# A change to a kernel

A Trainium2 kernel in Tile. Each change is traced through the code before it is run; then its result is given, and at the end why.

## The kernel

This version passes the check below. Parts that the changes do not touch are left out, as marked.

~~~python
from contextlib import ExitStack
import concourse.bass as bass
import concourse.tile as tile
from concourse import mybir
from concourse.masks import make_identity
from concourse._compat import with_exitstack
FP = mybir.dt.float32
BF = mybir.dt.bfloat16
F8 = mybir.dt.float8e4
U8 = mybir.dt.uint8
U32 = mybir.dt.uint32
AF = mybir.ActivationFunctionType
ALU = mybir.AluOpType
AX = mybir.AxisListType
PSUM = bass.MemoryType.PSUM
P = 128
MAGIC = 12582912.0
NEG = -1.0e30
LN_EPS = 1e-5
Q_EPS = 1e-5
@with_exitstack
def flamingo_kernel(
# ... lines 23 to 47 left out
):
    nc = tc.nc
    B, S, D = x.shape
    M = mem.shape[1]
    E = wgT.shape[0]
    F = w1.shape[2]
    NT = S // P
    NK = D // P
    NM = M // P
    NF = F // P
    NH = 16
    HD = D // NH
    CAP = S // E
    HALF = 512
    def pool(stack, name, bufs=1, side=None, space=None):
        kw = {"name": name, "bufs": bufs}
        if side is not None:
            kw["side"] = side
        if space is not None:
            kw["space"] = space
        return stack.enter_context(tc.tile_pool(**kw))
    const = pool(ctx, "const")
    xpool = pool(ctx, "xres")
    ident = const.tile([P, P], FP, tag="ident", name="ident")
    make_identity(nc, ident)
    ident_bf = const.tile([P, P], BF, tag="ident_bf", name="ident_bf")
    nc.vector.tensor_copy(ident_bf, ident)
    ones = const.tile([P, P], FP, tag="ones", name="ones")
    nc.gpsimd.memset(ones, 1.0)
    magic = const.tile([P, 1], FP, tag="magic", name="magic")
    nc.gpsimd.memset(magic, MAGIC)
    iota_e = const.tile([P, E], FP, tag="iota_e", name="iota_e")
# ... lines 80 to 82 left out
    for b in range(B):
        xt = xpool.tile([P, NT, D], FP, tag=f"x{b}", name=f"x{b}")
        xs.append(xt)
    gates = const.tile([P, 4], FP, tag="gates", name="gates")
    graw = const.tile([P, 4], FP, tag="graw", name="graw")
# ... lines 88 to 91 left out
    rT = const.tile([P, NK, E], FP, tag="rT", name="rT")
    nc.gpsimd.dma_start(out=rT, in_=routerT.rearrange("(k p) e -> p k e", p=P))
    bq_t = const.tile([P, NK], FP, tag="bq", name="bq_t")
    nc.gpsimd.dma_start(out=bq_t, in_=bq)
    bk_t = const.tile([P, NK], FP, tag="bk", name="bk_t")
    nc.gpsimd.dma_start(out=bk_t, in_=bk)
    bv_t = const.tile([P, NK], FP, tag="bv", name="bv_t")
    nc.gpsimd.dma_start(out=bv_t, in_=bv)
    bo_t = const.tile([P, D], FP, tag="bo", name="bo_t")
    nc.gpsimd.dma_start(out=bo_t, in_=bo.to_broadcast([P, D]))
    b1_t = const.tile([P, E, NF], FP, tag="b1", name="b1_t")
    nc.gpsimd.dma_start(out=b1_t, in_=b1)
    eps_c = const.tile([P, 1], FP, tag="eps_c", name="eps_c")
# ... lines 105 to 107 left out
    def ln_part(b, j, tag):
        if j == 0:
            mv_of[b] = stat.tile([P, NT, 2], FP, tag="mv", name=f"mv_{tag}_{b}", bufs=6)
        bn = stat.tile([P, 6], FP, tag="bn", name=f"bn_{tag}_{b}_{j}")
        nc.vector.bn_stats(bn, xs[b][:, j, :])
        nc.vector.bn_aggr(mv_of[b][:, j, :], bn)
    def tables(var, w, tag):
        lv = stat.tile([P, w], FP, tag=f"lv{w}", name=f"lv_{tag}")
        nc.scalar.activation(lv, var, AF.Ln, bias=eps_c)
        r0 = stat.tile([P, w], FP, tag=f"r0{w}", name=f"r0_{tag}", bufs=4)
        nc.scalar.activation(r0, lv, AF.Exp, scale=-0.5)
        return r0
    def newton(var, r0, w, tag, eng):
        ve = stat.tile([P, w], FP, tag=f"ve{w}", name=f"ve_{tag}")
        eng.tensor_scalar(ve, var, LN_EPS, None, ALU.add)
        q1 = stat.tile([P, w], FP, tag=f"q1{w}", name=f"q1_{tag}")
        q2 = stat.tile([P, w], FP, tag=f"q2{w}", name=f"q2_{tag}")
        rstd = stat.tile([P, w], FP, tag=f"rstd{w}", name=f"rstd_{tag}", bufs=6)
        if w == 1:
            eng.tensor_scalar(q1, r0, r0, ve, ALU.mult, ALU.mult)
        else:
            q0 = stat.tile([P, w], FP, tag=f"q0{w}", name=f"q0_{tag}")
# ... lines 130 to 133 left out
        return rstd
    def rsqrt(var, w, tag, eng):
        return newton(var, tables(var, w, tag), w, tag, eng)
    def ln_stats(b, tag, eng):
        mv = mv_of.pop(b)
        return mv[:, :, 0], rsqrt(mv[:, :, 1], NT, f"{tag}_{b}", eng)
    def normalise(dst, b, j, mean, rstd):
        nc.vector.tensor_scalar(
            dst, xs[b][:, j, :], mean, rstd, ALU.subtract, ALU.mult
        )
    def evacuate(i, dst, src):
        if i % 2:
            nc.vector.tensor_copy(dst, src)
        else:
            nc.scalar.copy(dst, src)
    ET = mybir.EngineType
    NQ = B * NT
    NS = NQ + E - 1
    RW = 2 * D + 4
    ROOM = NQ * P
# ... lines 154 to 159 left out
    wmean = sortp.tile([P, 3, E], FP, tag="wmean", name="wmean")
    oh_all = sortp.tile([P, NQ, E], BF, tag="oh_all", name="oh_all")
    rank_all = sortp.tile([P, NQ], FP, tag="rank_all", name="rank_all")
    ws_all = sortp.tile([P, 2, NS], FP, tag="ws_all", name="ws_all")
    widx = sortp.tile([P, NS], U32, tag="widx", name="widx")
    ridx = sortp.tile([P, NS], U32, tag="ridx", name="ridx")
    pos = const.tile([P, NQ], U32, tag="pos", name="pos")
    earlier = sortp.tile([P, P], BF, tag="earlier", name="earlier")
# ... lines 168 to 172 left out
    ones_b = sortp.tile([P, P], BF, tag="ones_b", name="ones_b")
    nc.gpsimd.memset(ones_b, 1.0)
    room_e = sortp.tile([P, E], FP, tag="room_e", name="room_e")
    for e in range(E):
        nc.gpsimd.memset(room_e[:, e : e + 1], float(e * ROOM))
    lane = sortp.tile([P, 1], FP, tag="lane", name="lane")
# ... lines 179 to 182 left out
    cnt = sortp.tile([P, E], FP, tag="cnt", name="cnt")
    first = sortp.tile([P, NS], FP, tag="first", name="first")
# ... lines 185 to 188 left out
    first_lane = sortp.tile([P, NS], FP, tag="first_lane", name="first_lane")
# ... lines 190 to 193 left out
    upto = sortp.tile([P, E, E], FP, tag="upto", name="upto")
# ... lines 195 to 197 left out
    eps_t = sortp.tile([P, 1], FP, tag="eps", name="eps_t")
    nc.vector.memset(eps_t, LN_EPS)
    def place_of(n):
        return (n // NT + 1) % B, n % NT
    back_of = {}
    def fetch_row(back, b, j):
        t = ((b - 1) % B) * NT + j
        nc.gpsimd.indirect_dma_start(
            out=back, out_offset=None, in_=y_d[:, :],
            in_offset=bass.IndirectOffsetOnAxis(ap=pos[:, t : t + 1], axis=0),
        )
        back_of[b, j] = back
    def add_row(b, j, eng):
        xt = xs[b][:, j, :]
        eng.tensor_tensor(xt, xt, back_of.pop((b, j)), ALU.add)
    row_stats = {}
    def row_0(j):
        add_row(0, j, nc.vector)
        bn = stat.tile([P, 6], FP, tag="bn", name=f"bn_r_{j}")
        nc.vector.bn_stats(bn, xs[0][:, j, :])
        mv = stat.tile([P, 2], FP, tag="mv1", name=f"mv_r_{j}", bufs=4)
        nc.vector.bn_aggr(mv, bn)
        row_stats[j] = mv, tables(mv[:, 1:2], 1, f"r_{j}")
# ... lines 221 to 225 left out
    w3_all = w3p.tile([P, 4, NK * D], FP, tag="w3", name="w3_all")
    def ln_tile(n, tag):
        b, j = place_of(n)
        bn = sst.tile([P, 6], FP, tag="bn", name=f"bn_{tag}_{n}")
        nc.vector.bn_stats(bn, xs[b][:, j, :])
        mv = sst.tile([P, 2], FP, tag="mv1", name=f"mv_{tag}_{n}")
        nc.vector.bn_aggr(mv, bn)
        ve = sst.tile([P, 1], FP, tag="ve1", name=f"ve_{tag}_{n}")
        nc.vector.tensor_scalar(ve, mv[:, 1:2], LN_EPS, None, ALU.add)
        lv = sst.tile([P, 1], FP, tag="lv1", name=f"lv_{tag}_{n}")
        nc.scalar.activation(lv, mv[:, 1:2], AF.Ln, bias=eps_t)
        r0 = sst.tile([P, 1], FP, tag="r01", name=f"r0_{tag}_{n}")
        nc.scalar.activation(r0, lv, AF.Exp, scale=-0.5)
        q0 = sst.tile([P, 1], FP, tag="q01", name=f"q0_{tag}_{n}")
        nc.vector.tensor_scalar(q0, r0, r0, ve, ALU.mult, ALU.mult)
        q1 = sst.tile([P, 1], FP, tag="q11", name=f"q1_{tag}_{n}")
        nc.vector.tensor_scalar(q1, q0, -0.5, 1.5, ALU.mult, ALU.add)
        rstd = sst.tile([P, 1], FP, tag=f"rs1{tag}", name=f"rstd_{tag}_{n}", bufs=4)
        nc.vector.tensor_scalar(rstd, q1, r0, None, ALU.mult)
        return mv, rstd
    def normalise_tile(dst, n, mv, rstd):
        b, j = place_of(n)
        nc.vector.tensor_scalar(
            dst, xs[b][:, j, :], mv[:, 0:1], rstd, ALU.subtract, ALU.mult
        )
    with ExitStack() as st:
# ... lines 252 to 259 left out
        scale0 = 1.0 / float(D) ** 0.5
        mem_of, raw_of, asum_of, xn_of, xnT_of, pr_of, prT_of, s_of = (
            {}, {}, {}, {}, {}, {}, {}, {}
        )
        oh_sum = None
        proj = {}
        def load_x(p):
            b = place_of(p * NT)[0]
            nc.sync.dma_start(out=xs[b], in_=x[b].rearrange("(t p) d -> p t d", p=P))
        def load_memT(p):
            b = place_of(p * NT)[0]
            t = (memc if p % 2 else memp).tile(
                [P, NK, M], FP, tag="memT", name=f"memT_{b}", bufs=1
            )
            nc.sync.dma_start(out=t, in_=memT[b].rearrange("(k p) m -> p k m", p=P))
            mk8 = wk.tile([P, M], U8, tag="mk8", name=f"mk8_{b}", bufs=1)
            nc.sync.dma_start(out=mk8, in_=mask[b : b + 1, :].to_broadcast([P, M]))
            mem_of[p] = [t, None, mk8, None, None]
        def load_first():
# ... lines 279 to 282 left out
            mk8 = wk.tile([P, M], U8, tag="mk8", name=f"mk8_{b}", bufs=1)
            nc.scalar.dma_start(out=mk8, in_=mask[b : b + 1, :].to_broadcast([P, M]))
            t = memp.tile([P, NK, M], FP, tag="memT", name=f"memT_{b}", bufs=1)
            m = memp.tile([P, NM, D], FP, tag="mem", name=f"mem_{b}")
            nc.sync.dma_start(out=xs[b][:, 0, :], in_=x_0[:, 0, :])
            for h in range(M // HALF):
                for k in range(0, NK, 2):
                    nc.sync.dma_start(
                        out=t[:, k : k + 2, bass.ts(h, HALF)],
                        in_=memT_0[:, k : k + 2, bass.ts(h, HALF)],
                    )
                nc.sync.dma_start(
                    out=xs[b][:, 1 + 2 * h : min(3 + 2 * h, NT), :],
                    in_=x_0[:, 1 + 2 * h : min(3 + 2 * h, NT), :],
                )
            for c in range(0, NM, 4):
                nc.sync.dma_start(out=m[:, c : c + 4, :], in_=mem_0[:, c : c + 4, :])
            mem_of[0] = [t, m, mk8, None, None]
        def load_mem(p):
            b = place_of(p * NT)[0]
            t = memp.tile([P, NM, D], FP, tag="mem", name=f"mem_{b}")
            nc.sync.dma_start(out=t, in_=mem[b].rearrange("(c p) d -> p c d", p=P))
            mem_of[p][1] = t
        def set_mask(p):
            mk8 = mem_of[p][2]
            bias = wk.tile([P, M], FP, tag="mbias", name=f"mbias_{p}")
            if p == 0:
                nc.vector.tensor_scalar(bias, mk8, -1.0, -NEG / scale0, ALU.add, ALU.mult)
            else:
                nc.scalar.activation(
                    bias, mk8, AF.Copy, scale=-NEG / scale0, bias=NEG / scale0
                )
            mem_of[p][3] = bias
        def set_valid(p):
            valid = sst.tile([P, 1], FP, tag="valid", name=f"valid_{p}")
            gv = sst.tile([P, 1], FP, tag="gv", name=f"gv_{p}")
            if p == 0:
                nc.vector.tensor_reduce(valid, mem_of[p][2], AX.X, ALU.max)
            else:
                junk = rawp.tile([P, NK * D], BF, tag="junk", name=f"junk_mk_{p}", bufs=1)
                nc.scalar.activation(junk[:, 0:M], mem_of[p][2], AF.Abs, accum_out=valid)
            nc.vector.tensor_scalar(gv, valid, 1.0, gate_x0, ALU.min, ALU.mult)
            mem_of[p][4] = gv
        def weight_load(q, eng=nc.sync):
            if q >= NWT:
                name, w = (("k", WkT), ("v", WvT), ("q", WqT), ("o", WoT))[q - NWT]
                t = w3_all[:, q % 4, :].rearrange("p (k o) -> p k o", k=NK)
                nc.sync.dma_start(out=t, in_=w.rearrange("(k p) o -> p k o", p=P))
                proj[name] = t
                return
            e, k = divmod(q, 3)
            raw = w3_all[:, q % 4, :]
            eng.dma_start(
                out=raw.rearrange("p (c f) -> p c f", c=NK),
                in_=(wgT, wuT, wdT)[k][e].rearrange("(c p) f -> p c f", p=P),
            )
            raw_of[q] = raw
        def weight_sum(q):
            asum = sst.tile([P, 1], FP, tag="asum", name=f"asum_{q}")
            junk = rawp.tile([P, NK * D], BF, tag="junk", name=f"junk_{q}", bufs=1)
            nc.scalar.activation(junk, raw_of[q], AF.Abs, accum_out=asum)
            asum_of[q] = asum
        def weight_scale(q):
            e, k = divmod(q, 3)
            tot = ps_1.tile([P, 512], FP, tag="tot", name=f"tot_{q}")
            nc.tensor.matmul(
                tot[:, 0:1], lhsT=ones, rhs=asum_of.pop(q), start=True, stop=True
            )
            m = wmean[:, k, e : e + 1]
            nc.vector.tensor_scalar(
                m, tot[:, 0:1], 1.0 / (D * D), Q_EPS, ALU.mult, ALU.max
            )
            sw = sst.tile([P, 1], FP, tag="sw", name=f"sw_{q}")
            nc.vector.reciprocal(sw, m)
            raw = raw_of[q]
            nc.vector.tensor_scalar(raw, raw, sw, 1.0, ALU.mult, ALU.min)
            nc.vector.tensor_scalar(raw, raw, -1.0, MAGIC, ALU.max, ALU.add)
        def weight_store(q):
            e, k = divmod(q, 3)
            t = rawp.tile([P, NK * D], F8, tag="tern", name=f"t_{q}", bufs=3)
            nc.scalar.activation(t, raw_of.pop(q), AF.Copy, bias=-MAGIC, saturate=False)
            nc.scalar.dma_start(
                out=tern_d[bass.ts(e, P), bass.ts(k, NK * D)], in_=t.bitcast(U8)
            )
        def prepare(n):
            mv, rstd = ln_tile(n, "a")
            xn = wk.tile([P, D], FP, tag="xn", name=f"a_xn_{n}")
            normalise_tile(xn, n, mv, rstd)
            xn_of[n] = xn
        def turn_x(n):
            xn = xn_of.pop(n)
            tp = ps_1.tile([P, NK, P], FP, tag="tpx", name=f"a_tp_{n}")
            for k in range(NK):
                nc.tensor.transpose(tp[:, k, :], xn[:, bass.ts(k, P)], ident)
            xnT = wk.tile([P, NK, P], FP, tag="xnT", name=f"a_xnT_{n}")
            nc.scalar.copy(xnT, tp)
            xnT_of[n] = xnT
        def scores(n):
            xnT, memT_t = xnT_of.pop(n), mem_of[n // NT][0]
            s_ps = ps_s.tile([P, M], FP, tag="s", name=f"a_s_{n}")
            for h in range(M // HALF):
                for k in range(NK):
                    nc.tensor.matmul(
                        s_ps[:, bass.ts(h, HALF)], lhsT=xnT[:, k, :],
                        rhs=memT_t[:, k, bass.ts(h, HALF)],
                        start=(k == 0), stop=(k == NK - 1),
                    )
            s_of[n] = s_ps
        def softmax(n):
            bias = mem_of[n // NT][3]
            pr = wk.tile([P, M], FP, tag="pr", name=f"a_pr_{n}")
            mx = sst.tile([P, 1], FP, tag="mx", name=f"a_mx_{n}")
            nc.vector.tensor_tensor_reduce(
                out=pr, in0=s_of.pop(n), in1=bias, scale=scale0, scalar=-3.0e38,
                op0=ALU.add, op1=ALU.max, accum_out=mx,
            )
            nmx = sst.tile([P, 1], FP, tag="nmx", name=f"a_nmx_{n}")
            nc.vector.tensor_scalar(nmx, mx, -1.0, None, ALU.mult)
            rs = sst.tile([P, 1], FP, tag="rs", name=f"a_rs_{n}")
            nc.scalar.activation(pr, pr, AF.Exp, bias=nmx, accum_out=rs)
            pr_of[n] = pr, rs
        def turn_p(n):
            pr = pr_of[n][0]
            prT = wk.tile([P, NM, P], FP, tag="prT", name=f"a_prT_{n}")
            for h in range(NM // 4):
                tp = ps_p.tile([P, 4, P], FP, tag="tp", name=f"a_tp2_{n}_{h}")
                for c in range(4):
                    nc.tensor.transpose(tp[:, c, :], pr[:, bass.ts(h * 4 + c, P)], ident)
                nc.scalar.copy(prT[:, bass.ts(h, 4), :], tp)
            prT_of[n] = prT
        def readout(n, between=None):
            prT, mem_t = prT_of.pop(n), mem_of[n // NT][1]
            o_ps = ps_1.tile([P, D], FP, tag="o", name=f"a_o_{n}")
            for c in range(NM):
                nc.tensor.matmul(
                    o_ps, lhsT=prT[:, c, :], rhs=mem_t[:, c, :],
                    start=(c == 0), stop=(c == NM - 1),
                )
                if between is not None:
                    between(c)
            return o_ps
        def finish(n, o_ps):
            b, j = place_of(n)
            rr = sst.tile([P, 1], FP, tag="rr", name=f"a_rr_{n}")
            nc.vector.reciprocal(rr, pr_of.pop(n)[1])
            co = sst.tile([P, 1], FP, tag="co", name=f"a_co_{n}")
            nc.vector.tensor_tensor(co, rr, mem_of[n // NT][4], ALU.mult)
            nc.vector.scalar_tensor_tensor(
                xs[b][:, j, :], o_ps, co, xs[b][:, j, :], ALU.mult, ALU.add
            )
        def early_keys(ps, h, ks=range(NK)):
            for k in ks:
                nc.tensor.matmul(
                    ps[:, bass.ts(h, HALF)], lhsT=proj["k"][:, k, 0:P],
                    rhs=mem_of[B - 1][0][:, k, bass.ts(h, HALF)],
                    start=(k == 0), stop=(k == NK - 1),
                )
        route_of = {}
        def route_1(n):
            mv, rstd = ln_tile(n, "b")
            xn = wk.tile([P, D], FP, tag="bxn", name=f"b_xn_{n}")
            normalise_tile(xn, n, mv, rstd)
            am = sst.tile([P, 1], FP, tag="am", name=f"b_am_{n}")
            nc.vector.tensor_reduce(am, xn, AX.X, ALU.max, apply_absolute_value=True)
            route_of[n] = xn, am
        def route_2(n):
            xn, am = route_of[n]
            tp = ps_1.tile([P, NK, P], FP, tag="tpx", name=f"b_tp_{n}")
            for k in range(NK):
                nc.tensor.transpose(tp[:, k, :], xn[:, bass.ts(k, P)], ident)
            xnT = wk.tile([P, NK, P], FP, tag="bxnT", name=f"b_xnT_{n}", bufs=1)
            nc.scalar.copy(xnT, tp)
            amc = sst.tile([P, 1], FP, tag="amc", name=f"b_amc_{n}")
            nc.vector.tensor_scalar(amc, am, Q_EPS, None, ALU.max)
            ra = sst.tile([P, 1], FP, tag="ra", name=f"b_ra_{n}")
            nc.vector.reciprocal(ra, amc)
            sx = sst.tile([P, 1], FP, tag="sx", name=f"b_sx_{n}")
            nc.vector.tensor_scalar(sx, ra, 127.0, None, ALU.mult)
            row = wk.tile([P, RW], U8, tag="row", name=f"b_row_{n}", bufs=3)
# ... lines 462 to 465 left out
            rx = sst.tile([P, 1], FP, tag="rx", name=f"b_rx_{n}")
# ... lines 467 to 471 left out
        def route_3(n):
            xnT, row = route_of[n]
            lg_ps = ps_1.tile([P, 512], FP, tag="lg", name=f"b_lgp_{n}")
            for k in range(NK):
                nc.tensor.matmul(
                    lg_ps[:, 0:E], lhsT=xnT[:, k, :], rhs=rT[:, k, :],
                    start=(k == 0), stop=(k == NK - 1),
                )
            lg = sst.tile([P, E], FP, tag="lg", name=f"b_lg_{n}")
            nc.vector.tensor_copy(lg, lg_ps[:, 0:E])
            m8 = sst.tile([P, 8], FP, tag="m8", name=f"b_m8_{n}")
            nc.vector.max(m8, lg)
            i8 = sst.tile([P, 8], U32, tag="i8", name=f"b_i8_{n}")
            nc.vector.max_index(i8, m8, lg)
            idx = sst.tile([P, 1], FP, tag="idx", name=f"b_idx_{n}")
            nc.vector.tensor_copy(idx, i8[:, 0:1])
            nc.vector.tensor_scalar(oh_all[:, n, :], iota_e, idx, None, ALU.is_equal)
        def route_4(n):
            nonlocal oh_sum
            oh = oh_all[:, n, :]
            rk_ps = ps_1.tile([P, 512], FP, tag="lg", name=f"b_rkp_{n}")
# ... lines 493 to 499 left out
            if n == NQ - 1:
                cnt_ps = rk_ps[:, E : 2 * E]
                nc.tensor.matmul(cnt_ps, lhsT=ones_b, rhs=oh_sum, start=True, stop=False)
                nc.tensor.matmul(cnt_ps, lhsT=ones_b, rhs=oh, start=False, stop=True)
                nc.vector.tensor_copy(cnt, cnt_ps)
            else:
                total = sst.tile([P, E], BF, tag="oh_sum", name=f"b_ohsum_{n}")
# ... lines 507 to 511 left out
            mine = sst.tile([P, E], FP, tag="mine", name=f"b_mine_{n}")
            nc.vector.tensor_tensor(mine, rk_ps[:, 0:E], oh, ALU.mult)
            nc.vector.tensor_reduce(rank_all[:, n : n + 1], mine, AX.X, ALU.add)
            place = sst.tile([P, E], FP, tag="place", name=f"b_place_{n}")
            nc.vector.tensor_tensor(place, room_e, oh, ALU.mult)
            plc = sst.tile([P, 1], FP, tag="plc", name=f"b_plc_{n}")
            nc.vector.tensor_reduce(plc, place, AX.X, ALU.add)
            to = sst.tile([P, 1], U32, tag="to", name=f"b_to_{n}")
            nc.vector.tensor_tensor(to, plc, rank_all[:, n : n + 1], ALU.add)
# ... lines 521 to 525 left out
        NWT = 3 * E
        def some_weights(h):
            q = h - 2
            if 0 <= q < NWT:
                weight_store(q)
            if 4 <= q + 4 < NWT + 4:
                weight_load(q + 4)
            if 0 <= q + 1 < NWT:
                weight_scale(q + 1)
            if 0 <= q + 2 < NWT:
                weight_sum(q + 2)
        load_first()
        def warm(n, count):
            tot = ps_1.tile([P, 512], FP, tag="tot", name=f"tot_pe_{n}")
            for i in range(count):
                nc.tensor.matmul(
                    tot, lhsT=idle[:, 0:P], rhs=idle, start=(i == 0), stop=(i == count - 1)
                )
        idle = rawp.tile([P, 512], BF, tag="idle", name="idle_pe", bufs=1)
        nc.vector.memset(idle, 1.0)
        warm(0, 18)
        nc.scalar.preload_act_table_set("natural_log_exp_and_others")
        prepare(0)
        set_mask(0)
        h = 0
        for n in range(-2, NQ):
# ... lines 552 to 566 left out
            if n == -2:
                for q in range(4):
                    weight_load(q, nc.scalar)
# ... lines 570 to 573 left out
            if n == 0:
                nc.scalar.activation(gates, graw, AF.Tanh)
                nc.scalar.preload_act_table_set("natural_log_exp_and_others")
# ... lines 577 to 597 left out
        def between(c):
            if c == 0:
                route_3(n - 2)
            elif c == 4:
                route_2(n - 1)
                route_4(n - 2)
            elif c == 5:
                route_3(n - 1)
        finish(n, readout(n, between))
        route_1(n)
        k0_ps = ps_s.tile([P, M], FP, tag="s", name="c_k_0")
# ... lines 609 to 615 left out
        kT_all = memp.tile([P, NK, M], FP, tag="mem", name="c_kT")
        v_all = memp.tile([P, NM, D], FP, tag="memT", name="c_v", bufs=1)
        acc_all = memp.tile([P, 4, 2, S], FP, tag="mem", name="c_acc")
# ... lines 619 to 621 left out
    with ExitStack() as st:
# ... lines 623 to 629 left out
        def small(shape, tag, dt=FP):
            return sortp.tile(shape, dt, tag=tag, name=f"b_{tag}")
        def per_tile(v):
            return v.unsqueeze(1).to_broadcast([P, NS, v.shape[-1]])
        def keys_0(o, n, ps, ks=range(NK)):
            for k in ks:
                nc.tensor.matmul(
                    ps, lhsT=wk_t[:, k, bass.ts(o, P)],
                    rhs=memT_of[0][:, k, bass.ts(n, HALF)],
                    start=(k == 0), stop=(k == NK - 1),
                )
            if k == NK - 1:
                nc.scalar.activation(
                    kT_all[:, o, bass.ts(n, HALF)], ps, AF.Identity, bias=bk_t[:, o : o + 1]
                )
        def values_0(c, ps, ks=range(NK)):
            for k in ks:
                nc.tensor.matmul(
                    ps, lhsT=memT_of[0][:, k, bass.ts(c, P)], rhs=wv_t[:, k, :],
                    start=(k == 0), stop=(k == NK - 1),
                )
            if k == NK - 1:
                nc.scalar.copy(v_all[:, c, :], ps)
        def output_bias(ps, k):
            nc.tensor.matmul(
                ps, lhsT=bv_t[:, k : k + 1].to_broadcast([P, P]), rhs=wo_t[:, k, :],
                start=(k == 0), stop=(k == NK - 1),
            )
            if k == NK - 1:
                nc.vector.tensor_tensor(bo_t, bo_t, ps, ALU.add)
        def bank(tag, name):
            return ps_g.tile(
                [P, D], FP, tag=tag, name=f"c_{name}", bufs=2 if tag[0] == "g" else 1
            )
        def some_terms(n):
            if n % NK == 0:
                filled.append(bank("fill", f"fill_{n}"))
            m, k = divmod(n, NK)
            if m == 1:
                output_bias(filled[-1], k)
            else:
                values_0((3, None, 5, 4)[m], filled[-1], range(k, k + 1))
# ... lines 672 to 675 left out
        def fetch(i):
            row = wk.tile([P, RW], U8, tag="row", name=f"b_row_{i}", bufs=4)
            nc.gpsimd.indirect_dma_start(
                out=row[:, :], out_offset=None, in_=rows_d[:, :],
                in_offset=bass.IndirectOffsetOnAxis(ap=ridx[:, i : i + 1], axis=0),
            )
            row_of[i] = row
        def fetch_w(i):
            wt = wt_p.tile([P, 3 * NK * D], U8, tag="wt", name=f"b_wt_{i}", bufs=6)
            nc.gpsimd.indirect_dma_start(
                out=wt[:, :], out_offset=None, in_=tern_d[:, :],
                in_offset=bass.IndirectOffsetOnAxis(ap=widx[:, i : i + 1], axis=0),
            )
            wt_of[i] = wt.bitcast(F8).rearrange("p (k c f) -> p k c f", k=3, c=NK)
# ... lines 690 to 738 left out
        def turn(src, tag, i, copy):
            tp = ps_1.tile([P, NK, P], BF, tag=f"t{tag[0]}", name=f"b_tp_{tag}_{i}")
            for k in range(NK):
                nc.tensor.transpose(tp[:, k, :], src[:, bass.ts(k, P)], ident_bf)
            dst = wk.tile([P, NK, P], BF, tag=tag, name=f"b_{tag}_{i}")
            copy(dst, tp)
            return dst
        def up(i):
            xT, w = xT_of.pop(i), wt_of[i]
            gu = []
            for m in range(2):
                ps = ps_g.tile([P, D], FP, tag=f"g{m}", name=f"b_g{m}_{i}")
                for k in range(NK):
                    nc.tensor.matmul(
                        ps, lhsT=xT[:, k, :], rhs=w[:, m, k, :],
                        start=(k == 0), stop=(k == NK - 1),
                    )
                gu.append(ps)
            gu_of[i] = gu
        def scales(i):
            c1 = sst.tile([P, 1], FP, tag="c1", name=f"b_c1_{i}", bufs=4)
            nc.gpsimd.tensor_tensor(
                c1, row_of[i][:, 2 * D : RW].bitcast(FP), ws_all[:, 0, i : i + 1], ALU.mult
            )
            c_of[i] = c1
        def square(i):
            r = wk.tile([P, D], FP, tag="r", name=f"b_r_{i}")
            nc.scalar.activation(r, gu_of[i][0], AF.Relu)
            nc.scalar.activation(r, r, AF.Square)
            h_of[i] = r
        def gate(i):
            r = h_of[i]
            h = wk.tile([P, D], FP, tag="h", name=f"b_h_{i}", bufs=3)
            nc.vector.tensor_tensor(h, gu_of.pop(i)[1], r, ALU.mult)
            hm = sst.tile([P, 1], FP, tag="hm", name=f"b_hm_{i}")
            nc.vector.tensor_reduce(hm, h, AX.X, ALU.max, apply_absolute_value=True)
            c1 = c_of.pop(i)
            hc = sst.tile([P, 1], FP, tag="hc", name=f"b_hc_{i}")
            nc.vector.tensor_scalar(hc, hm, c1, Q_EPS, ALU.mult, ALU.max)
            rh = sst.tile([P, 1], FP, tag="rh", name=f"b_rh_{i}")
            nc.vector.reciprocal(rh, hc)
            kh = sst.tile([P, 1], FP, tag="kh", name=f"b_kh_{i}", bufs=4)
            nc.vector.tensor_scalar(kh, rh, 127.0, c1, ALU.mult, ALU.mult)
            cg = sst.tile([P, 1], FP, tag="cg", name=f"b_cg_{i}", bufs=6)
            nc.gpsimd.tensor_tensor(cg, hc, ws_all[:, 1, i : i + 1], ALU.mult)
            h_of[i], cg_of[i] = (h, kh), cg
        def whole_1(i):
            h, kh = h_of[i]
            nc.scalar.activation(h, h, AF.Identity, bias=magic, scale=kh)
        def whole_2(i):
            h, _ = h_of.pop(i)
            hi = wk.tile([P, D], BF, tag="hi", name=f"b_hi_{i}", bufs=3)
            nc.vector.tensor_scalar(hi, h, -MAGIC, 127.0, ALU.add, ALU.min)
            hi_of[i] = hi
        def down(i, hT, tag="y"):
            y_ps = ps_g.tile(
                [P, D], FP, tag=tag, name=f"b_y_{i}", bufs=1 if tag == "y" else 2
            )
            w = wt_of.pop(i)
            for k in range(NK):
                nc.tensor.matmul(
                    y_ps, lhsT=hT[:, k, :], rhs=w[:, 2, k, :],
                    start=(k == 0), stop=(k == NK - 1),
                )
            y_of[i] = y_ps
        def store_y(i):
            y = wk.tile([P, D], FP, tag="y", name=f"b_ys_{i}", bufs=3)
            nc.scalar.activation(y, y_of.pop(i), AF.Copy, scale=cg_of.pop(i))
            nc.sync.dma_start(out=y_d[bass.ts(i, P), :], in_=y)
# ... lines 808 to 880 left out
        def normal_0(j):
            mv, r0 = row_stats.pop(j)
            rstd = newton(mv[:, 1:2], r0, 1, f"c_{j}", nc.vector)
            nmr = stat.tile([P, 1], FP, tag="nmr1", name=f"nmr_r_{j}")
            nc.vector.tensor_scalar(nmr, mv[:, 0:1], rstd, -1.0, ALU.mult, ALU.mult)
            nc.scalar.activation(
                acc_all[:, j, 0, :], xs[0][:, j, :], AF.Identity, bias=nmr, scale=rstd
            )
# ... lines 889 to 899 left out
    with ExitStack() as st:
        big = pool(st, "c_big")
        wk = pool(st, "c_work", bufs=2)
        class Ring:
            def __init__(self, pool_, count):
                self.pool_, self.count, self.given = pool_, count, 0
            def tile(self, shape, dtype, tag, name):
                self.given += 1
                return self.pool_.tile(
                    shape, dtype, tag=f"{tag}{self.given % self.count}", name=name, bufs=1
                )
        ps_s = ps_t = Ring(pool(st, "c_ps_r", bufs=1, space=PSUM), 7)
        ps_o = pool(st, "c_ps_o", bufs=1, space=PSUM)
        scale1 = 1.0 / float(HD) ** 0.5
        EB = 9
        ET = mybir.EngineType
# ... lines 916 to 918 left out
        NG = B * NK
        U = 16
        AHEAD = 21
        LAG = 4
        T0 = NG * U - AHEAD + 1
        R0 = T0 - 15
        ones_bf = big.tile([P, P], BF, tag="ones_bf", name="c_ones_bf")
        nc.gpsimd.memset(ones_bf, 1.0)
        pieces = []
        for i in range(2):
            t = big.tile([P, NT, 4, HD], BF, tag=f"pc{i}", name=f"c_pc_{i}")
            nc.gpsimd.memset(t, 0.0)
            pieces.append(t)
        kT_of = {g: kT_all[:, g % NK, :] for g in range(NG)}
        qT_of, oT_of = {}, {}
        mxn_of, mT_of, e_of, acc_of, ou_of, rec_of = {}, {}, {}, {}, {}, {}
        rstd_of, xn_of, xnT_of = {}, {}, {}
        o_bank = ps_o.tile([P, S], FP, tag="o", name="c_o")
        def load_memory(b):
            t = memc.tile([P, NK, M], FP, tag="memT", name=f"c_memT_{b}", bufs=1)
            nc.sync.dma_start(out=t, in_=memT[b].rearrange("(k p) m -> p k m", p=P))
            memT_of[b] = t
        def normal_act(tag, b, j):
            xn = wk.tile([P, D], FP, tag="xn", name=f"{tag}_xn_{b}_{j}")
            rstd, nmr = rstd_of[tag, b]
            nc.scalar.activation(
                xn, xs[b][:, j, :], AF.Identity, bias=nmr[:, j : j + 1],
                scale=rstd[:, j : j + 1],
            )
            return xn
        def row_scales(tag, b):
            mean, rstd = ln_stats(b, tag, nc.gpsimd)
            nmr = stat.tile([P, NT], FP, tag=f"nmr{tag}", name=f"nmr_{tag}_{b}", bufs=B - 1)
            nc.gpsimd.tensor_tensor(nmr, mean, rstd, ALU.mult)
            nc.gpsimd.tensor_scalar(nmr, nmr, -1.0, None, ALU.mult)
            rstd_of[tag, b] = rstd, nmr
        def normalise_q(b, j):
            if j == 0:
                xnT_of[b] = [
                    big.tile([P, 2, S], FP, tag="e", name=f"c_xnT_{b}_{i}", bufs=EB)
                    for i in range(2)
                ]
            xn_of[b, j] = normal_act("c", b, j)
        def turn_q(b, j, by_act=1):
            xn = xn_of.pop((b, j))
            tp = ps_s.tile([P, 4, P], FP, tag="s", name=f"c_tpx_{b}_{j}")
            for k in range(NK):
                nc.tensor.transpose(tp[:, k, :], xn[:, bass.ts(k, P)], ident)
            for i in range(2):
                evacuate(i // by_act, xnT_of[b][i][:, :, bass.ts(j, P)], tp[:, 2 * i : 2 * i + 2, :])
        def project_q(b):
            xnT = xnT_of.pop(b)
            for o in range(NK):
                ps = ps_s.tile([P, 512], FP, tag="s", name=f"c_q_{b}_{o}")
# ... lines 973 to 977 left out
                qT = big.tile([P, S], FP, tag="qT", name=f"c_qT_{b}_{o}", bufs=6)
# ... lines 979 to 983 left out
        def part(h):
            return range(NK) if h is None else range(2 * h, 2 * h + 2)
        def project_k(g, n, h=None):
            b, o = divmod(g, NK)
            if h != 1:
                open_of["k", g, n] = ps_s.tile([P, 512], FP, tag="s", name=f"c_k_{g}_{n}")
# ... lines 990 to 996 left out
            if h == 0:
                return
            del open_of["k", g, n]
            nc.scalar.activation(
                kT_of[g][:, bass.ts(n, HALF)], ps, AF.Identity, bias=bk_t[:, o : o + 1]
            )
        def project_v(b, c, h=None, ps=None):
            if h != 1:
                open_of["v", b, c] = ps or ps_s.tile(
# ... lines 1006 to 1013 left out
            if h == 0:
                return
            del open_of["v", b, c]
            nc.scalar.copy(v_all[:, c, :], ps)
        def project_out(b):
            for j in range(NT):
                ps = ps_s.tile([P, 512], FP, tag="s", name=f"c_out_{b}_{j}")
# ... lines 1021 to 1025 left out
                y = wk.tile([P, D], FP, tag="xn", name=f"c_y_{b}_{j}")
# ... lines 1027 to 1030 left out
        def score_pairs(t):
            todo_t = todo_s = ()
            if t >= 0 and t < NG * U:
                g, k = divmod(t, U)
                c, p = divmod(k, 2)
                todo_t = (2 * p, 2 * p + 1) if t < T0 else range(4)
            u = t + AHEAD
            if u < NG * U:
                gs, ks = divmod(u, U)
                jn, ph = divmod(ks, 2)
                j, n = divmod(jn, 2)
                if ks == 0:
                    mxn_of[gs] = stat.tile(
                        [P, NT, 4, 2], FP, tag="cmxn", name=f"c_mxn_{gs}"
                    )
                todo_s = (2 * ph, 2 * ph + 1)
            s_of, t_of = {}, {}
            for kind, i in (
                [("s", i) for i in todo_s[:1]] + [("t", i) for i in todo_t]
                + [("s", i) for i in todo_s[1:]]
            ):
                if kind == "s":
                    s_of[i] = ps_s.tile([P, HALF], FP, tag="s", name=f"c_s_{u}_{i}")
                else:
                    t_of[i] = ps_t.tile([P, S], FP, tag="s", name=f"c_t_{t}_{i}")
            for i in todo_t:
                r = slice(i * HD, i * HD + 3)
                nc.tensor.matmul(
                    t_of[i], lhsT=ones_bf[r, :], rhs=mT_of[g][r, :], start=True, stop=False
                )
            for i in todo_s:
                r = slice(i * HD, (i + 1) * HD)
                nc.tensor.matmul(
                    s_of[i], lhsT=qT_of[gs][r, bass.ts(j, P)],
                    rhs=kT_of[gs][r, bass.ts(n, HALF)], start=True, stop=True,
                )
            for i in todo_t:
                r = slice(i * HD, (i + 1) * HD)
                nc.tensor.matmul(
                    t_of[i], lhsT=kT_of[g][r, bass.ts(c, P)], rhs=qT_of[g][r, :],
                    start=False, stop=True,
                )
            for m, i in enumerate(todo_t):
                if m % 2 == 0:
                    e_of[t + m // 2] = e_t = big.tile(
                        [P, 2, S], FP, tag="e", name=f"c_e_{t + m // 2}", bufs=EB
                    )
                nc.scalar.activation(e_t[:, i % 2, :], t_of[i], AF.Exp)
            for i in todo_s:
                nc.vector.tensor_reduce(
                    mxn_of[gs][:, j, i, n : n + 1], s_of[i], AX.X, ALU.max
                )
        def split_maxima(g):
            mxn, pc = mxn_of.pop(g), pieces[g % 2]
            mm = stat.tile([P, NT, 4], FP, tag="cmm", name=f"c_mm_{g}")
            nc.vector.tensor_reduce(mm, mxn, AX.X, ALU.max)
            nm = stat.tile([P, NT, 4], FP, tag="cnm", name=f"c_nm_{g}")
            nc.gpsimd.tensor_scalar(nm, mm, -1.0, None, ALU.mult)
            for i in range(3):
                nc.gpsimd.tensor_copy(pc[:, :, :, i], nm)
                if i < 2:
                    nc.gpsimd.tensor_tensor(nm, nm, pc[:, :, :, i], ALU.subtract)
        def turn_maxima(g):
            tp = ps_s.tile([P, NT, P], BF, tag="s", name=f"c_mtp_{g}")
            for j in range(NT):
                nc.tensor.transpose(
                    tp[:, j, :], pieces[g % 2][:, j].rearrange("p i d -> p (i d)"), ident_bf
                )
            mT = wk.tile([P, S], BF, tag="mT", name=f"c_mT_{g}")
            nc.scalar.copy(mT, tp.rearrange("p j q -> p (j q)"))
            mT_of[g] = mT
        def weigh(g, c, h):
            b, o = divmod(g, NK)
            hs = bass.ts(h, S // 2)
            for i in range(4):
                nc.tensor.matmul(
                    o_bank[i * HD : (i + 1) * HD, hs],
                    lhsT=v_all[:, c, bass.ts(o * 4 + i, HD)],
                    rhs=e_of[g * U + 2 * c + i // 2][:, i % 2, hs],
                    start=(c == 0 and h == 0), stop=(c == NM - 1 and h == 1),
                )
            if c == NM - 1 and h == 1:
                ou_of[g] = wk.tile([P, S], FP, tag="ou", name=f"c_ou_{g}", bufs=1)
                nc.scalar.copy(ou_of[g], o_bank)
        one_chain = list(range(2, NG - 2))
        chains = []
        def add_chunks(t):
            g, k = divmod(t, U)
            c, p = divmod(k, 2)
            if c == 0 or (g == NG - 1 and c >= NM - 2):
                return
            if c == 4 and (g not in one_chain or p == 0):
                return
            eng = nc.vector if t >= T0 else nc.gpsimd
            h = 1 if g in one_chain else c // 4
            if c == 1 or c == 5 and g not in one_chain:
                turn = chains.count(p) % 2
                chains.append(p)
                acc = acc_all[:, 2 * turn + p]
                acc_of[g, h, p] = acc
                eng.tensor_tensor(acc, e_of[t - 2], e_of[t], ALU.add)
            else:
                acc = acc_of[g, h, p]
                eng.tensor_tensor(acc, acc, e_of[t], ALU.add)
        def sum_chunks(g, h):
            ps = ps_s.tile([P, S], FP, tag="s", name=f"c_sum_{g}_{h}")
            terms = [(acc_of[g, h, 0], acc_of[g, h, 1])]
            if g == NG - 1 and h == 1:
                terms += [
                    (e_of[g * U + 2 * c], e_of[g * U + 2 * c + 1]) for c in (NM - 2, NM - 1)
                ]
            for n, term in enumerate(terms):
                for i in range(4):
                    nc.tensor.matmul(
                        ps[i * HD : (i + 1) * HD, :], lhsT=ones[:, 0:HD],
                        rhs=term[i // 2][:, i % 2, :],
                        start=(n == 0), stop=(n == len(terms) - 1),
                    )
            if h == 1 and g == NG - 1:
                return ps
            if h == 0 or g in one_chain:
                rec_of[g] = wk.tile([P, S], FP, tag="rec", name=f"c_rec_{g}", bufs=1)
# ... lines 1153 to 1155 left out
        def divide(g, q):
            rq = rec_of[g][:, bass.ts(q, P)]
            nc.vector.reciprocal(rq, rq)
            if q == NT - 1:
                oT = big.tile([P, S], FP, tag="oT", name=f"c_oT_{g}", bufs=5)
                eng = nc.vector if g == NG - 2 else nc.gpsimd
                eng.tensor_tensor(oT, ou_of.pop(g), rec_of[g], ALU.mult)
                oT_of[g] = oT
        out_of, tp_of = {}, {}
        def reuse_memory():
            t = memc.tile([P, 2, NK, D], FP, tag="memT", name="c_wo_d_w", bufs=1)
            nc.sync.dma_start(out=t[:, 0], in_=WoT.rearrange("(k p) o -> p k o", p=P))
            nc.sync.dma_start(
                out=t[:, 1], in_=w1[0, :, 0:D].rearrange("(k p) f -> p k f", p=P)
            )
            xt = w3p.tile([P, NK, B, S], FP, tag="w3", name="d_xnT")
            return t[:, 0], t[:, 1], xt
        def normal_d(b, j, mean, rstd):
            xn = wk.tile([P, D], FP, tag="xn", name=f"d_xn_{b}_{j}")
            nc.vector.tensor_scalar(
                xn, xs[b][:, j, :], mean, rstd, ALU.subtract, ALU.mult
            )
            return xn
        def turn_d(pool_, tag, b, j, xn, eng):
            tp = pool_.tile([P, NK, P], FP, tag=tag, name=f"d_tp_{b}_{j}")
            for k in range(NK):
                nc.tensor.transpose(tp[:, k, :], xn[:, bass.ts(k, P)], ident)
            if eng is None:
                return tp
            leave_d(tp, b, j, eng)
        def leave_d(tp, b, j, eng):
            dst = d_xnT[:, :, b, bass.ts(j, P)]
            if eng is nc.scalar:
                nc.scalar.copy(dst, tp)
            else:
                nc.vector.tensor_copy(dst, tp)
        def ln_last(j):
            bn = stat.tile([P, 6], FP, tag="bn", name=f"bn_e_{j}")
            nc.vector.bn_stats(bn, xs[B - 1][:, j, :])
            mv = stat.tile([P, 2], FP, tag="mv1", name=f"mv_e_{j}", bufs=4)
            nc.vector.bn_aggr(mv, bn)
            return mv[:, 0:1], rsqrt(mv[:, 1:2], 1, f"e_{j}", nc.vector)
        def out_begin(j):
            ps = ps_s.tile([P, 512], FP, tag="s", name=f"c_out_{B - 1}_{j}")
            for o in range(NK - 1):
                nc.tensor.matmul(
                    ps, lhsT=oT_of[NG - NK + o][:, bass.ts(j, P)], rhs=wo_last[:, o, :],
                    start=(o == 0), stop=False,
                )
            out_of[j] = ps
        def out_end(j):
            nc.tensor.matmul(
                out_of[j], lhsT=oT_of[NG - 1][:, bass.ts(j, P)], rhs=wo_last[:, NK - 1, :],
                start=False, stop=True,
            )
            xt = xs[B - 1][:, j, :]
            nc.vector.scalar_tensor_tensor(
                xt, out_of.pop(j), gate_x1, xt, ALU.mult, ALU.add
            )
        def divide_last(j, ps):
            q = bass.ts(j, P)
            g = NG - 1
            if j == 0:
                oT_of[g] = big.tile([P, S], FP, tag="oT", name=f"c_oT_{g}", bufs=5)
            rq = rec_of[g][:, q]
            nc.vector.tensor_tensor(rq, rq, ps[:, q], ALU.add)
            nc.vector.reciprocal(rq, rq)
            nc.vector.tensor_tensor(oT_of[g][:, q], ou_of[g][:, q], rq, ALU.mult)
        LEAD = AHEAD + 2
# ... lines 1225 to 1232 left out
        xnT_of[0] = [
            big.tile([P, 2, S], FP, tag="e", name=f"c_xnT_0_{i}", bufs=EB) for i in range(2)
# ... lines 1235 to 1240 left out
        for t in range(-LEAD, NG * U + LAG):
# ... lines 1242 to 1282 left out
            for b, w, d in [(1, 4, t + LEAD)] + [(b, 8, t + 84 - b * NK * U) for b in (2, 3)]:
                if 0 <= d < 4 * w and d % w == 0:
                    back = (
                        acc_all[:, d // w, 0, :] if b == 1 else
                        wk.tile([P, D], FP, tag="xn", name=f"b_back_{b}_{d}")
# ... lines 1288 to 1352 left out
    with ExitStack() as st:
# ... lines 1354 to 1358 left out
        NW = 4
        FW = F // NW
# ... lines 1361 to 1364 left out
        for e in range(E):
            w1c, w2c = [], []
            for n in range(NW):
# ... lines 1368 to 1370 left out
                t = wp.tile([P, NK, FW], FP, tag="w", name=f"d_w1_{e}_{n}")
# ... lines 1372 to 1375 left out
            for n in range(NW):
                t = wp.tile([P, NF // NW, D], FP, tag="w", name=f"d_w2_{e}_{n}")
# ... lines 1378 to 1381 left out
            b2_t = wk.tile([P, D], FP, tag="b2", name=f"d_b2_{e}")
            nc.gpsimd.dma_start(out=b2_t, in_=b2[e : e + 1, :].to_broadcast([P, D]))
            hT = wk.tile([P, NF, B * CAP], FP, tag="hT", name=f"d_hT_{e}")
            for f in range(NF):
                ps = ps_h.tile([P, 512], FP, tag="h", name=f"d_h_{e}_{f}")
# ... lines 1387 to 1400 left out
            for half in range(B * CAP // P):
                last = e == E - 1 and half == B * CAP // P - 1
                for o in ((slice(0, D // 2), slice(D // 2, D)) if last else (slice(0, D),)):
                    ps = ps_o.tile([P, D], FP, tag="o", name=f"d_o_{e}_{half}_{o.start}")
# ... lines 1405 to 1428 left out
def kernel(**inputs):
# ... lines 1430 to 1433 left out
    E, _, F = a["L1_ffn_w1"].shape
# ... lines 1435 to 1460 left out
    args = [
        nc.dram_tensor(k, v.shape, mybir.dt.from_np(v.dtype), kind="ExternalInput").ap()
        for k, v in arrays.items()
    ]
    args.append(nc.dram_tensor("out_0", a["x"].shape, FP, kind="ExternalOutput").ap())
# ... lines 1466 to 1470 left out
~~~

## The check

Each version is built for the chip and then run in the instruction-level simulator with its race detector on. The run must end, and the outputs must be finite and agree with the reference within bounds. A version can fail by a data race, a semaphore race, a deadlock, NaN or inf, wrong values, a read of memory that it has not written, or a refusal by the build. The simulator fills memory that was never written with NaN and refuses most reads of bytes that still belong to an earlier tile. Tile gives a tile its slot at its first write; tiles of one tag take their slots in the order in which the code first writes them, while other ready work may be reordered; a deadlock over slots is found when the kernel is built. The race detector takes semaphore waits and drains, with what follows from them, as order. Queue order serves between TensorE's matmuls and transposes, except in the row-tile case below; on another engine it does not order a compute instruction's write after an earlier compute instruction's read, whatever the distance. It also counts as data races, when nothing orders them, two engines on one PSUM bank and 32-partition quadrant, reads included; two matmuls from different row tiles of one tiling mode into one bank and quadrant; and two Pool instructions in which different Q7 cores both read or both write the same 16 partitions, the cores being counted from each operand's start partition. A wait on an engine's compute instruction covers its earlier compute instructions. Most reads of SBUF or PSUM bytes last written under another tensor's name are refused, padding included.

## Change 1, to the kernel above

~~~diff
--- before.py
+++ after.py
@@ -323,7 +323,7 @@
                 nc.scalar.activation(junk[:, 0:M], mem_of[p][2], AF.Abs, accum_out=valid)
             nc.vector.tensor_scalar(gv, valid, 1.0, gate_x0, ALU.min, ALU.mult)
             mem_of[p][4] = gv
-        def weight_load(q, eng=nc.sync):
+        def weight_load(q):
             if q >= NWT:
                 name, w = (("k", WkT), ("v", WvT), ("q", WqT), ("o", WoT))[q - NWT]
                 t = w3_all[:, q % 4, :].rearrange("p (k o) -> p k o", k=NK)
@@ -332,7 +332,7 @@
                 return
             e, k = divmod(q, 3)
             raw = w3_all[:, q % 4, :]
-            eng.dma_start(
+            nc.sync.dma_start(
                 out=raw.rearrange("p (c f) -> p c f", c=NK),
                 in_=(wgT, wuT, wdT)[k][e].rearrange("(c p) f -> p c f", p=P),
             )
@@ -566,14 +566,14 @@
                 warm(1, 10)
             if n == -2:
                 for q in range(4):
-                    weight_load(q, nc.scalar)
+                    weight_load(q)
+                nc.scalar.activation(gates, graw, AF.Tanh)
+                nc.scalar.preload_act_table_set("natural_log_exp_and_others")
             if 0 <= n + 1 < NQ:
                 softmax(n + 1)
             if n + 3 < NQ:
                 prepare(n + 3)
             if n == 0:
-                nc.scalar.activation(gates, graw, AF.Tanh)
-                nc.scalar.preload_act_table_set("natural_log_exp_and_others")
                 set_valid(0)
             if 0 <= n - 2 < NQ - 3:
                 route_3(n - 2)
@@ -929,6 +929,8 @@
             t = big.tile([P, NT, 4, HD], BF, tag=f"pc{i}", name=f"c_pc_{i}")
             nc.gpsimd.memset(t, 0.0)
             pieces.append(t)
+        def quarter_of(i, h):
+            return (i + 2 * h) % 4
         kT_of = {g: kT_all[:, g % NK, :] for g in range(NG)}
         qT_of, oT_of = {}, {}
         mxn_of, mT_of, e_of, acc_of, ou_of, rec_of = {}, {}, {}, {}, {}, {}
@@ -1053,11 +1055,14 @@
                     s_of[i] = ps_s.tile([P, HALF], FP, tag="s", name=f"c_s_{u}_{i}")
                 else:
                     t_of[i] = ps_t.tile([P, S], FP, tag="s", name=f"c_t_{t}_{i}")
-            for i in todo_t:
-                r = slice(i * HD, i * HD + 3)
-                nc.tensor.matmul(
-                    t_of[i], lhsT=ones_bf[r, :], rhs=mT_of[g][r, :], start=True, stop=False
-                )
+            for h in range(2):
+                for i in todo_t:
+                    r = slice(quarter_of(i, h) * HD, quarter_of(i, h) * HD + 3)
+                    hs = bass.ts(h, S // 2)
+                    nc.tensor.matmul(
+                        t_of[i][:, hs], lhsT=ones_bf[r, :], rhs=mT_of[g][r, hs],
+                        start=(h == 0), stop=False,
+                    )
             for i in todo_s:
                 r = slice(i * HD, (i + 1) * HD)
                 nc.tensor.matmul(
@@ -1077,8 +1082,9 @@
                     )
                 nc.scalar.activation(e_t[:, i % 2, :], t_of[i], AF.Exp)
             for i in todo_s:
+                r = quarter_of(i, j // 2)
                 nc.vector.tensor_reduce(
-                    mxn_of[gs][:, j, i, n : n + 1], s_of[i], AX.X, ALU.max
+                    mxn_of[gs][:, j, r, n : n + 1], s_of[i], AX.X, ALU.max
                 )
         def split_maxima(g):
             mxn, pc = mxn_of.pop(g), pieces[g % 2]
@@ -1112,7 +1118,7 @@
             if c == NM - 1 and h == 1:
                 ou_of[g] = wk.tile([P, S], FP, tag="ou", name=f"c_ou_{g}", bufs=1)
                 nc.scalar.copy(ou_of[g], o_bank)
-        one_chain = list(range(2, NG - 2))
+        one_chain = [g for g in range(2, NG - 2) if g not in (3, 7, 11)]
         chains = []
         def add_chunks(t):
             g, k = divmod(t, U)
~~~

### Trace

1. The hunks, in order.
- `weight_load` loses its `eng` argument.
- The raw weight DMA into `w3_all[:, q % 4, :]` always issues on `nc.sync`.
- At `n == -2` the four loads go to the sync queue, and the Tanh into `gates` with the table preload moves from `n == 0` to `n == -2`.
- New helper `quarter_of(i, h) = (i + 2h) % 4`.
- In `score_pairs` the seeding matmul into `t_of[i]` (PSUM ring `ps_t`) becomes two matmuls, one per column half, with operand partitions chosen by `quarter_of`.
- The maximum of head `i` goes to slot `quarter_of(i, j // 2)` of `mxn_of[gs]`.
- `one_chain` drops groups 3, 7 and 11, which touches `acc_all`, `chains` and `sum_chunks`.

2. Sizes. `bn_stats` takes a row of D, and `[P, D]` fp32 tiles are single matmul outputs. `turn_q` has a `[P, 4, P]` tile filled over `range(NK)` and evacuates all four blocks, so NK = 4, D = 512, HD = 32. `o_bank` is `[P, S]` fp32 and each tile of `pieces` is `[P, NT, 4, HD]`, with `divide` over `q` up to NT - 1; `acc_all[:, j, 0, :]` holds a row of D, so S = 512 and NT = 4. U = 16 with `c = k // 2` gives NM = 8. `b in (2, 3)` points to B = 4 and NG = 16. A tile `t_of[i]` is 512 fp32, 2048 bytes, exactly one bank, on all 128 partitions.

3. Weight loads on the sync queue. Slots `q % 4` = 0, 1, 2, 3 of `w3_all` are unchanged, source and destination are both fp32, so no cast is asked of the hardware queue. Loads with q of 4 and above already came through `weight_load(q + 4)` with the default engine. The readers `weight_sum` and `weight_scale` read `raw_of[q]`, a view of the same tile, and Tile places the wait on the DMA's completion. Only the timing changes: the loads queue behind those of `load_first`.

4. The moved Tanh. It reads `graw`, allocated in `const`; lines 88 to 91, which follow its allocation, are left out. They precede the loop at either position, so whatever fills `graw` is traced before the read. The readers of the gates (`set_valid` with `gate_x0`, first at `n == 0` as printed) now come later than the write. On ScalarE the preload of `natural_log_exp_and_others` still follows directly. The read-after-write order holds.

5. Does the layout of the maxima match the new read? Write side: `mxn_of[gs][:, j, r, n]` with `r = quarter_of(i, j // 2)`. For j = 0, 1: r = i. For j = 2, 3: i = 0, 1, 2, 3 give r = 2, 3, 0, 1. This is a permutation for each j, so all 4 x 4 x 2 slots are written before `split_maxima` reduces them. `turn_maxima` transposes `pieces[:, j]` so that `mT` partition `r * 32 + d`, column `j * 128 + p` holds piece d. Read side: half h covers columns 256h to 256h + 255, which are j = 2h, 2h + 1, so `j // 2 == h`. For i = 0, h = 1 the read is `mT[64:67, 256:512]`, where head 0 was stored. The values line up.

6. Accumulation flags in `t_of[i]`. h = 0 has `start=True` on columns 0 to 255; h = 1 has `start=False` on 256 to 511. The Trainium skill, "PSUM — Partial Sum Buffer", states that the first flag clears the written-bits of the whole bank on the quadrants written, and that a matmul without it overwrites where the bit is clear. So h = 1 overwrites its columns and sets their bits, and the closing `kT`/`qT` matmul with `start=False` accumulates over all 512. In issue order the arithmetic is right.

7. Which row tiles write one bank? The Trainium skill, "TensorE: Matmul & The Clock Gate", states that the row tile follows the start partition of `lhsT` and `rhs`. Before the change both writers of `t_of[i]` started at partition `i * 32`: the seed with `slice(i * HD, i * HD + 3)` and the score with `slice(i * HD, (i + 1) * HD)`. One bank, one row tile. After it, at t = 0 (g = 0, c = 0, p = 0, `todo_t = (0, 1)`):
- h = 0, i = 0: partitions 0 to 2, bank of `t_of[0]`, columns 0 to 255.
- h = 0, i = 1: partitions 32 to 34, bank of `t_of[1]`.
- h = 1, i = 0: partitions 64 to 66, bank of `t_of[0]`, columns 256 to 511.
- h = 1, i = 1: partitions 96 to 98, bank of `t_of[1]`.
- two score matmuls into `s_of[i]`, other banks.
- closing matmuls: i = 0 from partition 0, i = 1 from partition 32, all columns.
At t = 1 (`todo_t = (2, 3)`) head 2 uses row tiles 64, then 0, then 64. Past T0 with `range(4)` the same pattern holds for every head. Each output covers 128 partitions, so all four quadrants of the bank are written from two row tiles of the same 32-row mode.

8. Does anything order those writes? All three are TensorE instructions on the same tile. The lines between them are other matmuls only: no read by another engine, no drain, no manual dependency. Tile gives two TensorE instructions queue order, and the check states that queue order does not serve across row tiles, and counts two such matmuls into one bank and quadrant as a race. Disjoint columns do not help: the PSUM page sets the rule by bank and quadrant and leaves synchronisation of row tiles to software. The h = 1 matmul's operands, `ones_bf` and `mT_of[g]`, are the same tiles the h = 0 matmul already waited for, so it carries no new semaphore wait that could cover the first write. The closing matmul also accumulates onto bytes written by row tile 64 from row tile 0. The conflict stands at the first trip with t = 0.

9. `one_chain`. It becomes [2, 4, 5, 6, 8, 9, 10, 12, 13]. By Python precedence `c == 1 or (c == 5 and g not in one_chain)` opens a chain. For g = 3, p = 0: `chains.count(0)` before it is 2 + 2 + 1 = 5, so c = 1 takes turn 1 (slot 2) and c = 5 takes turn 0 (slot 0), the slot group 2 used (count 4). Turns still alternate. Whether `sum_chunks(2, 1)` is traced before that overwrite, and when `sum_chunks(3, 0)` is called, lies in lines 1242 to 1352 and 1153 to 1155, left out. The use of `acc_all[:, d // w, 0, :]` as `back` also sits there. Any fault here would come at t near 58, after step 8's.

10. Weighing. Steps 3 to 6 close on printed lines. No tile or pool grows, and the new operands start at partitions 0, 32, 64, 96 as the old ones did, so the build should accept the kernel. Step 9 is undecided but later in the run. Step 8 is certain on every schedule and arises at the first seeding of `t_of[0]`. The forecast is a data race: two row tiles writing one PSUM bank with only queue order between them.

Verdict before the run: it fails with a data race (chance of passing: 7 in 100).

### Result

The version failed with a data race.

~~~text
PsumBankConflict: PSUM bank conflict (core 0): PE WRITE(c_t_0_0_4749) and the earlier PE WRITE(c_t_0_0_4749) both use PSUM bank 6, partitions 0-31, and nothing orders them: the earlier instruction is PE instruction #1794 and engine PE is only synchronized with PE instructions through #1790. PSUM collision: two Tensor Engine matmuls from different row tiles (stationary operands at SBUF partitions 0 and 64, tiling mode 32x128) write the same PSUM bank quadrant (partitions 0-127 and 0-127) without ordering. The PE array runs different row tiles of one tiling mode concurrently; on trn2 this is NRT error 1004 (PSUM_COLLISION) at 4 or more fp32 columns per matmul and silently wrong sums at 1-2 columns.
Prior Instruction I-4752 :  PE Matmult wait:S[Activation_49]>=352 out=[dt.float32@c_t_0_0_4749_set:[[512, 128], [1, 256]]] in=[dt.bfloat16@c_mT_0_4740_set:[[512, 3], [1, 256]], dt.bfloat16@c_ones_bf_4470_set:[[128, 3], [1, 128]]] start_tensor_calc=True stop_tensor_calc=False tile_size=(32, 128) tile_position=(0, 0) ldweights=False 
Current Instruction I-4754 :  PE Matmult out=[dt.float32@c_t_0_0_4749_set+256:[[512, 128], [1, 256]]] in=[dt.bfloat16@c_mT_0_4740_set+33024:[[512, 3], [1, 256]], dt.bfloat16@c_ones_bf_4470_set+8192:[[128, 3], [1, 128]]] start_tensor_calc=False stop_tensor_calc=False tile_size=(32, 128) tile_position=(64, 0) ldweights=False 
~~~

## Trying a fix

Steps 7 and 8 found this fault: the clash on `c_t_0_0` is between `quarter_of(0, 0)` and `quarter_of(0, 1)`, operands at partitions 0 and 64, bank 6. PE #1794 is synchronized only through #1790. Head `i` needs one row tile, which its closing matmul fixes at `i * HD`.

~~~diff
--- before.py
+++ after.py
@@ -931,5 +931,5 @@
             pieces.append(t)
         def quarter_of(i, h):
-            return (i + 2 * h) % 4
+            return i
         kT_of = {g: kT_all[:, g % NK, :] for g in range(NG)}
         qT_of, oT_of = {}, {}
~~~

Both seed halves and the closing matmul of each head now use one row tile, so queue order serves. The maxima follow through the same helper, and the second half still overwrites cleared bits. The split seed, sync loads, early Tanh and shorter `one_chain` stay. The risk is groups 3, 7 and 11: their extra sums take ring tiles at left-out call sites. The alternating slots repeat the pattern of groups 0 and 1, so a pass is likely. Chance of passing: 82 in 100.

The patched version passed the check.

The run confirms that one row tile per head ends the conflict, with no wait added; the patched version was not run on a chip. The patch cures the fault and gives up only the rotation over row tiles, leaving `h` unused in `quarter_of`. "PE #1794 is synchronized only through #1790" misreads the message: #1794 is the earlier instruction, and engine PE is synchronized through #1790. The kept hunks passed together, none tested alone. The forecast's extra sums guess at left-out call sites.

## Why change 1 failed

The rule is in the message and in the Trainium skill, "PSUM — Partial Sum Buffer", which agree: different row tiles of one tiling mode may not write one bank and quadrant at once, and software must order them. Before the change the seed and the closing matmul of each `t_of[i]` both started at `i * HD`, so queue order sufficed.

A chip would be harmed too: that page reports error 1004 at 4 or more columns, and these matmuls write 256 (not run on a chip).

The trace in hindsight. Steps 7 and 8 are the deciding steps, and both hold.

Step 9's doubt about `one_chain` rested on left-out lines, but it wrongly counts all of lines 1242 to 1352 among them: lines 1283 to 1287, with `acc_all[:, d // w, 0, :]` as `back`, are printed. The patched version keeps that edit, the sync-queue loads and the earlier Tanh, and passes with all three in the simulator. Step 4 rested on left-out lines for the filling of `graw`. Step 3 assumed fp32 weights, whose dtype is not printed. The message confirms step 2's inferred row of 512.

The patched version also keeps the split seed of step 6, with its `start=(h == 0)`, and its outputs agree with the reference. The rotated layout argued in step 5 was never compared with it: the race stopped the first run, and the patched version does not rotate.

To carry over. When a change moves the start partition of a small-K matmul's operands or splits it by columns, list the operand start partition of every matmul that writes that PSUM bank. Two different row tiles of one tiling mode that write one bank and quadrant need real synchronisation, even on disjoint columns.
